# A change to a kernel

A Trainium2 kernel in raw Bass. Each change is traced through the code before it is run; then its result is given, and at the end why.

## The inputs

From the reference program:

~~~python
kernel_name = 'mk_adj_preln_d1_adj_r2_e80e70'
~~~

The reference program's inputs, by name, type and shape:

~~~text
x: float32 [2048, 256]
adj: int32 [2048, 2048]
nodemask: int32 [2048]
L0_gnn_h_target: float32 [2048, 256]
L0_gnn_ln1_scale: float32 [256]
L0_gnn_ln1_bias: float32 [256]
L0_gnn_Wq: float32 [256, 256]
L0_gnn_bq: float32 [256]
L0_gnn_Wk: float32 [256, 256]
L0_gnn_bk: float32 [256]
L0_gnn_Wv: float32 [256, 256]
L0_gnn_bv: float32 [256]
L0_gnn_Wo: float32 [256, 256]
L0_gnn_bo: float32 [256]
L0_gnn_ln2_scale: float32 [256]
L0_gnn_ln2_bias: float32 [256]
L0_gnn_W1: float32 [256, 1024]
L0_gnn_W2: float32 [1024, 256]
~~~

## The kernel

This version passes the check below. Parts that the changes do not touch are left out, as marked.

~~~python
from contextlib import ExitStack
import concourse.bass as bass
from concourse import mybir
ALU = mybir.AluOpType
ACT = mybir.ActivationFunctionType
AX = mybir.AxisListType
F32 = mybir.dt.float32
F32R = mybir.dt.float32r
I32 = mybir.dt.int32
P = 128
N = 2048
D = 256
H = 8
HD = D // H
F = 4 * D
EPS = 1e-5
NEG = 1e30
HUGE = 3e38
QSCALE = -float(HD) ** -0.5
NB = N // P
DC = D // P
FC = F // P
GT = 512
GB = GT // P
NG = N // GT
HG = P // HD
PAIR = 2 * P
NPAIR = N // PAIR
CH = 1024
# ... lines 30 to 37 left out
RING = 3
# ... lines 39 to 44 left out
PR = 4
MR = 16
CR = HG
FR = 4
POOL_LOW = (1, 3)
VECTOR_LOW = tuple(f for f in range(FC) if f not in POOL_LOW)
def program(nc, x, adj, nodemask, h_target, ln1_scale, ln1_bias, Wq, bq, Wk, bk, Wv, bv, Wo, bo,
            ln2_scale, ln2_bias, W1, W2, out):
    with ExitStack() as ctx:
        def sb(name, shape, dt=F32):
            return ctx.enter_context(nc.sbuf_tensor(name, shape, dt))
        def sem(name):
            return ctx.enter_context(nc.semaphore(name))
        parts_scr = nc.dram_tensor("parts_scr", (2, D, N), F32).ap()
        bias_scr = nc.dram_tensor("bias_scr", (D,), F32).ap()
        ctx_scr = nc.dram_tensor("ctx_scr", (D, N), F32).ap()
        ht_scr = nc.dram_tensor("ht_scr", (N, D), F32).ap()
        kst = sb("kst", [P, H, N], F32R)
        qst = sb("qst", [P, 2, H, PAIR], F32R)
        vals = sb("vals", [P, NB, D])
        prob = sb("prob", [P, PR, N])
        probT = sb("probT", [P, 2, NB, PAIR])
        mask = sb("mask", [P, 2, 2, N])
        cpart = sb("cpart", [P, CR, PAIR])
        csum = sb("csum", [P, 2, PAIR])
        cin0 = sb("cin0", [P, DC, GT])
        ident = sb("ident", [P, P])
        part_sel = sb("part_sel", [P, HD])
        head_sel_r = sb("head_sel_r", [H, D], F32R)
        minhalf = sb("minhalf", [P, MR])
        minrow = sb("minrow", [P, MR // 2])
        denrow = sb("denrow", [P, 2, 2, H])
        rden = sb("rden", [P, NB, H])
# ... lines 78 to 85 stand in the diff
        stats = sb("stats", [P, GB, 6])
        mv = sb("mv", [P, 2, GB, 2])
        vareps = sb("vareps", [P, 2, GB])
# ... lines 89 to 95 stand in the diff
        ofs = D + 3 * DC * D
# ... lines 97 to 109 stand in the diff
        ofs = 12 * GB
# ... lines 111 to 119 stand in the diff
        gelh, gell = (k1[:, s * FC * GT:(s + 1) * FC * GT].rearrange("p (c n) -> p c n", c=FC)
                      for s in range(2))
        ofs = 2 * FC * GT
        w12l = k1[:, ofs:ofs + 2 * FC * D].rearrange("p (w n) -> p w n", w=2)
        ofs += 2 * FC * D
        hidTh, hidTl = (k1[:, ofs + s * DC * GT:ofs + (s + 1) * DC * GT].rearrange("p (c n) -> p c n", c=DC)
# ... lines 126 to 128 left out
        ofs += 2 * DC * GT
        rdT = k1[0:H, ofs:ofs + 4 * GT].rearrange("p (g s n) -> p g s n", g=2, s=2)
# ... lines 131 to 143 left out
        score = [ctx.enter_context(nc.psum_tensor(f"score{i}", [P, CH], F32)) for i in range(2)]
        trA = ctx.enter_context(nc.psum_tensor("trA", [P, GT], F32))
        trB = ctx.enter_context(nc.psum_tensor("trB", [P, GT], F32))
        pv = ctx.enter_context(nc.psum_tensor("pv", [P, GT], F32))
        trC = ctx.enter_context(nc.psum_tensor("trC", [P, GT], F32))
        ring = (trA, trB, trC)
        bank = [score[0][:, 0:GT], score[0][:, GT:CH], score[1][:, 0:GT], score[1][:, GT:CH],
                trA[:, :], trB[:, :], pv[:, :], trC[:, :]]
        s_rows = sem("mask_and_biases_loaded")
        s_w1 = sem("ln1_loaded")
        s_wq = sem("query_weights_loaded")
        s_wk = sem("key_weights_loaded")
        s_wv = sem("value_weights_loaded")
# ... lines 157 to 164 stand in the diff
        s_adj0 = sem("adj_loaded0")
        s_adj1 = sem("adj_loaded1")
        s_psel = sem("part_selector_ready")
        s_biases = sem("biases_copied")
        s_zero = sem("constants_zeroed")
        s_const = sem("constants_ready")
        s_stat = sem("stats_taken")
        s_mv1 = sem("moments_x")
# ... lines 173 to 175 left out
        s_relu = sem("relu_done")
        s_xn = sem("normalised")
        s_sc = sem("scaled")
        s_tp = sem("rows_transposed")
        s_tc = sem("transposes_shifted")
        s_prj = sem("projected")
        s_vp = sem("values_projected")
        s_hi = sem("high_part")
# ... lines 184 to 192 stand in the diff
        s_bst = sem("output_bias_stored")
        s_qst = [sem(f"queries_stacked{b}") for b in range(2)]
        s_hts = sem("targets_stored")
        s_htin = sem("targets_loaded")
        s_m0 = sem("first_mask_ready")
# ... lines 198 to 223 left out
        s_hsel = sem("head_selector_ready")
# ... lines 225 to 247 left out
        def rows(a, g):
            return a.rearrange("(b p) d -> p b d", p=P)[:, g * GB:(g + 1) * GB, :]
        def wait(eng, s, value):
            if isinstance(value, int) and value <= 0:
                return
            eng.wait_ge(s, value)
# ... lines 254 to 268 left out
        def wait_emptied(eng, i, at):
            first = isinstance(i, int) and i == 0
            before = at - RING
# ... lines 272 to 277 left out
            wait(eng, s, n if first else (i - 1) * IN_BODY[who] + n)
        block = ctx.enter_context(nc.Block())
        STEPS = [("t", 0)] + [("s", g) for g in range(NG)] + [("t", g) for g in range(1, NG)]
        SOURCES = [k for k, (kind, _) in enumerate(STEPS) if kind == "s"]
        LAST_SOURCE = SOURCES[-1]
        def is_source(k):
            return STEPS[k][0] == "s"
        def sources_until(k):
            return sum(1 for j in SOURCES if j <= k)
        def targets_until(k):
            return k + 1 - sources_until(k)
        def tokens(k):
            return xs[k // NG][:, k % NG * GB:(k % NG + 1) * GB, :]
        def turned(k):
            return turned_ring[:, k % 2, :, :]
        def slice_of(k, c):
            return ((sources_until(k) if is_source(k) else targets_until(k)) - 1) * DC + c
        def split_halves(k, c):
# ... lines 296 to 302 stand in the diff
                mask[:, b, :, :].bitcast(I32),
                adj[bass.ds(pair * PAIR, PAIR), :].rearrange("(b p) n -> p b n", p=P)).then_inc(s, 16)
        def load_queries(sp, pair, b):
            for quad in range(4):
                sp.dma_start(
                    qst[HD * quad:HD * (quad + 1), b, :, :].bitcast(F32),
                    parts_scr[QUADRANTS[quad], :, bass.ds(pair * PAIR, PAIR)].rearrange(
                        "(h d) n -> d h n", d=HD)).then_inc(s_qst[b], 16)
        @block.sync
        def _(sp):
            def load_rows(k):
                kind, g = STEPS[k]
# ... lines 315 to 332 stand in the diff
            for r, b in enumerate((bo, ln1_bias)):
                sp.dma_start(brow[:, r, :], b.rearrange("(a d) -> a d", a=1)).then_inc(s_wb, 16)
# ... lines 335 to 362 stand in the diff
                p, c = v // DC, v % DC
                pair = i * PAIRS_IN_BODY + p
                sp.wait_ge(s_sumc, i * (BU // HG) + v + 1)
                sp.nop(nofuse=True)
                sp.dma_start(ctx_scr[c * P:(c + 1) * P, bass.ds(pair * PAIR, PAIR)],
                             csum[:, v % 2, :]).then_inc(s_cst[v % 2], 16)
            def refill(i, p):
# ... lines 370 to 372 left out
                load_adj(sp, pair + 2, (s_adj0, s_adj1)[p])
# ... lines 374 to 399 left out
            sp.wait_ge(s_bst, 16)
            for dst, v in ((s2_bc, ln2_scale), (b2_bc, ln2_bias), (bo_bc, bias_scr)):
                sp.dma_start(dst, v.rearrange("(a d) -> a d", a=1).to_broadcast([P, D])).then_inc(s_w3, 16)
            sp.wait_ge(s_trA, len(SCALAR_FULLS) * NPAIR * H)
            sp.dma_start(htin, rows(ht_scr, 0)).then_inc(s_htin, 16)
            sp.wait_ge(s_pv, NPAIR * H)
# ... lines 406 to 411 left out
            for g in range(NG):
                if g >= 1:
                    sp.wait_ge(s_out, 16 * g)
                sp.dma_start(xres, rows(x, g)).then_inc(s_xr, 16)
                if g + 1 < NG:
                    sp.wait_ge(s_h2, GB * (g + 1))
                    sp.dma_start(htin, rows(ht_scr, g + 1)).then_inc(s_htin, 16)
                if g + 1 < NG:
                    sp.wait_ge(s_y2, GB * (g + 1))
                    sp.dma_start(rows(out, g), xres).then_inc(s_out, 16)
            for j in range(GB):
                sp.wait_ge(s_y2, GB * (NG - 1) + j + 1)
                sp.dma_start(rows(out, NG - 1)[:, j, :], xres[:, j, :]).then_inc(s_out, 16)
            sp.wait_ge(s_out, 16 * (NG - 1 + GB))
        @block.gpsimd
        def _(pool):
            pool.memset(ident[:], 0.0).then_inc(s_zero, 1)
            pool.memset(head_sel, 0.0).then_inc(s_zero, 1)
            pool.memset(half_neg[:], -0.5).then_inc(s_const, 1)
# ... lines 431 to 437 stand in the diff
                               in_=head_sel.rearrange("h (g d) -> h g d", d=HD),
                               compare_op=ALU.not_equal, fill=1.0, base=0,
                               pattern=[[-1, H], [0, HD]], channel_multiplier=1).then_inc(s_const, 1)
            pool.wait_ge(s_const, 1)
            PIECES = 16
# ... lines 443 to 447 left out
            def root(k):
                g = STEPS[k][1]
                pool.wait_ge(s_mv2, GB * (k + 1))
                if is_source(k):
                    pool.wait_ge(s_mv1, GB * sources_until(k))
                    small(pool.tensor_scalar(eps_x[:, k, :], mv_x[:, k, :, 1], EPS, EPS, ALU.add, ALU.mult))
                    small(pool.tensor_tensor(var_h[:, k, :], mv_h[:, k, :, 1], eps_x[:, k, :], ALU.add))
                else:
                    small(pool.tensor_scalar(var_h[:, k, :], mv_h[:, k, :, 1], EPS, None, ALU.add))
                small(pool.tensor_tensor(root_h[:, k, :], var_h[:, k, :], half_neg[:], ALU.pow))
                if k == 0:
                    pool.wait_ge(s_rowsT, 2)
                small(pool.tensor_tensor(rstd_h[:, k, :], root_h[:, k, :], nmaskf[:, g * GB:(g + 1) * GB], ALU.mult))
                small(pool.tensor_tensor(mean_r[:, k, :], mv_h[:, k, :, 0], rstd_h[:, k, :], ALU.mult))
                pool.tensor_scalar(nbias_h[:, k, :], mean_r[:, k, :], -1.0, None, ALU.mult).then_inc(s_r2, 1)
# ... lines 463 to 470 stand in the diff
                w = 2 * N // PIECES
                a = mask[:, b, :, :].rearrange("p a n -> p (a n)")[:, k * w:(k + 1) * w]
                pool.wait_ge(s, count)
                pool.nop(nofuse=True)
# ... lines 475 to 480 stand in the diff
                    p, j = t // (PCH // 2), t % (PCH // 2)
                    pp = (p - 1) % 2
                    fresh = not (last and p == 1)
                    pool.wait_ge(s_mx, i * BCH + 2 * t + 2)
                    if t >= MR // 2 or not (isinstance(i, int) and i == 0):
# ... lines 486 to 511 left out
            def add_x(g):
                for j in range(GB):
                    pool.wait_ge(s_y1, GB * g + j + 1)
                    pool.wait_ge(s_xr, 16 * (g + 1))
                    pool.tensor_tensor(xres[:, j, :], xres[:, j, :], ht2[:, g % 2 * GB + j, :], ALU.add).then_inc(s_y2, 1)
# ... lines 517 to 527 left out
            low_weights(1, s_w2s)
            for g in range(NG):
                gelu_low(g)
                if g + 1 < NG:
                    norm3(g + 1)
# ... lines 533 to 544 stand in the diff
                    t = tokens(k)[:, j, :]
                    act.activation(t, t, ACT.Identity, bias=nbias_h[:, k, j:j + 1],
                                   scale=rstd_h[:, k, j:j + 1]).then_inc(s_xn, 1)
            def high(k, c):
# ... lines 549 to 586 stand in the diff
                if t % (ROWS * H) == 0:
                    wait(act, s_den, i * PAIRS_IN_BODY + p - 1)
                a = prob[:, (t + PR // 2) % PR, :]
                act.activation(a, a, ACT.Exp, bias=minrow[:, t % (MR // 2):t % (MR // 2) + 1], scale=-1.0,
                               accum_out=denrow[:, p % 2, c, h:h + 1]).then_inc(s_exp, 1)
            def copy_full(i, u, j):
                at = SCALAR_FULLS.index(j)
                if isinstance(i, int) and i == 0 and u == 0 and at == 0:
                    act.wait_ge(s_hts, 16 * NG)
                    act.wait_ge(s_tp, DC * len(STEPS))
                if at == 0:
                    wait(act, s_pv, i * BU + u - 1)
                wait(act, s_trA, (i * BU + u) * len(SCALAR_FULLS) + at + 1)
                c, b = j // 4, j % 4 * 4
                act.activation(
                    probT[:, u % 2, b:b + 4, c * P:(c + 1) * P],
                    ring[ring_index(u, j) % RING][:].rearrange("p (s t) -> p s t", t=P), ACT.Copy).then_inc(s_evA, 1)
            def copy_context(i, u):
                wait(act, s_pv, i * BU + u + 1)
                if u % HG == 0:
                    wait(act, s_sum, i * (BU // HG) + u // HG)
                act.activation(cpart[:, u % CR, :], pv[:, 0:PAIR], ACT.Copy).then_inc(s_ctx, 1)
# ... lines 609 to 630 left out
            def copy_rden(g):
                act.wait_ge(s_rt, g + 1)
                b = g if g < 2 else 4 + g
                act.activation(rdT[:, g % 2, 0, :], bank[b][0:H, :], ACT.Copy).then_inc(s_rtc, 1)
# ... lines 635 to 644 left out
            def mask3(g):
                for j in range(GB):
# ... lines 647 to 649 left out
                    act.activation(ht2[:, g % 2 * GB + j, :], hid[:, j, :], ACT.Copy,
                                   scale=nmaskf[:, g * GB + j:g * GB + j + 1]).then_inc(s_n3, 1)
            def copy3(g):
                for c in range(DC):
# ... lines 654 to 657 left out
                    act.activation(hidTh[:, c, :], bank[2 + c], ACT.Copy).then_inc(s_c3, 1)
            def gelu(g):
                for f in range(FC):
# ... lines 661 to 663 left out
                    for dst in (gel[:, f, :], gelh[:, f, :]):
                        act.activation(dst, bank[4 + f % 2], ACT.Gelu_apprx_tanh).then_inc(s_g, 1)
# ... lines 666 to 675 left out
        def _(dve):
            count = [0]
            def moments(k, src_stats, dst, s_dst):
                for j in range(GB):
                    dve.bn_stats(src_stats[:, j, :], tokens(k)[:, j, :]).then_inc(s_stat, 1)
                count[0] += GB
                dve.wait_ge(s_stat, count[0])
                for j in range(GB):
                    dve.bn_aggr(dst[:, k, j, :], src_stats[:, j, :]).then_inc(s_dst, 1)
            def moments_x(k):
                n = sources_until(k)
                dve.wait_ge(s_xin[k], 16)
# ... lines 688 to 767 stand in the diff
                if isinstance(i, int) and i == 0 and u == 0 and at == 0:
                    dve.wait_ge(s_hts, 16 * NG)
                    dve.wait_ge(s_tp, DC * len(STEPS))
                if at == 0:
                    wait(dve, s_pv, i * BU + u - 1)
                wait(dve, s_trD, (i * BU + u) * len(VECTOR_FULLS) + at + 1)
                c, b = j // 4, j % 4 * 4
# ... lines 775 to 777 left out
            def masked_min(i, n):
                t, half = n // 2, n % 2
                p, c = n // PCH, (n % UCH) // 2
                if n % PCH == 0:
                    if isinstance(i, int) and i == 0 and n == 0:
                        dve.wait_ge(s_m0, 1)
                    else:
                        dve.wait_ge(s_m, 16 * (i * PAIRS_IN_BODY + n // PCH))
                if isinstance(i, int) and i == 0 and n == PR:
                    dve.wait_ge(s_hts, 16 * NG)
                    dve.wait_ge(s_tp, DC * len(STEPS))
                dve.wait_ge(s_qk, i * BCH + n + 1)
                dve.nop(nofuse=True)
                dve.tensor_tensor_reduce(
                    out=prob[:, (t + PR // 2) % PR, half * CH:(half + 1) * CH], in0=score[n % 2][:],
                    in1=mask[:, p % 2, c, half * CH:(half + 1) * CH], scale=1.0, scalar=HUGE,
                    op0=ALU.add, op1=ALU.min, accum_out=minhalf[:, n % MR:n % MR + 1]).then_inc(s_mx, 1)
            def copy_sum(i, v):
                wait(dve, s_sum, i * (BU // HG) + v + 1)
                wait(dve, s_cst[v % 2], 16 * (i * (BU // HG // 2) + v // 2))
                dve.tensor_copy(csum[:, v % 2, :], ring[sum_index(v) % RING][:, 0:PAIR]).then_inc(s_sumc, 1)
            def denominators(i, p):
                pair = i * PAIRS_IN_BODY + p
                wait(dve, s_exp, (pair + 1) * ROWS * H)
# ... lines 802 to 832 left out
            def normalise(g):
                dve.wait_ge(s_cin[g], 16)
                for c in range(DC):
                    dve.wait_ge(s_rb, DC * g + c + 1)
                    dve.tensor_tensor(cins[g][:, c, :], bank[2 + c], cins[g][:, c, :],
                                      ALU.mult).then_inc(s_cn, 1)
            def middle(g):
# ... lines 840 to 875 left out
                for j in range(GB):
                    dve.wait_ge(s_n1, GB * g + j + 1)
                    dve.scalar_tensor_tensor(hid[:, j, :], hid[:, j, :], rstd[:, b, j:j + 1], b2_bc,
                                             ALU.mult, ALU.add).then_inc(s_n2, 1)
            def back(g, j):
                if g >= 0:
                    dve.wait_ge(s_f2, GB * g + j + 1)
                    r = ht2[:, g % 2 * GB + j, :]
                    dve.tensor_tensor(r, bank[6 + j % 2][:, 0:D], r, ALU.add).then_inc(s_y1, 1)
# ... lines 885 to 906 left out
            for g in range(NG):
# ... lines 908 to 912 left out
                if g + 2 < NG:
                    normalise(g + 2)
                for j in range(GB - 1):
                    back(g, j)
                if g + 1 < NG:
                    hidden_low(g + 1)
                back(g, GB - 1)
# ... lines 920 to 935 stand in the diff
            def project(k, m):
                w = wqkv[:, 1 if is_source(k) else 0, :, :]
                if k == 0:
# ... lines 939 to 948 stand in the diff
                n = sources_until(k) - 1
                if n == 0:
                    pe.wait_ge(s_wv, 16)
                wait(pe, s_ve, 2 * (n - 1) + half + 1)
                for j in (2 * half, 2 * half + 1):
                    for c in range(DC):
                        mm = pe.matmul(bank[4 + half][:, j % 2 * D:(j % 2 + 1) * D],
# ... lines 956 to 998 stand in the diff
                for k in range(CH // GT):
                    at = half * CH + k * GT
                    mm = pe.matmul(score[n % 2][:, k * GT:(k + 1) * GT],
                                   qst[:, p % 2, h, c * P:(c + 1) * P], kst[:, h, at:at + GT],
                                   start=True, stop=True)
                mm.then_inc(s_qk, 1)
# ... lines 1005 to 1010 stand in the diff
                wait_emptied(pe, i, at if isinstance(i, int) and i == 0 else ring_index(u + BU, j))
                dst = ring[at % RING]
                for b in range(4):
                    col = (j % 4 * 4 + b) * P
                    mm = pe.transpose(dst[:, b * P:(b + 1) * P], prob[:, (t + PR // 2) % PR, col:col + P], ident[:])
                mm.then_inc(mine, 1)
            def context(i, u):
                h = u % H
                wait(pe, s_evD, (i * BU + u + 1) * len(VECTOR_FULLS))
                wait(pe, s_evA, (i * BU + u + 1) * len(SCALAR_FULLS))
                wait(pe, s_ctx, i * BU + u)
                for k in range(NB // HG):
                    for j in range(HG):
                        sblk = HG * k + j
                        mm = pe.matmul(pv[HD * j:HD * (j + 1), 0:PAIR], vals[:, sblk, h * HD:(h + 1) * HD],
                                       probT[:, u % 2, sblk, :], start=(k == 0), stop=(k == NB // HG - 1))
                mm.then_inc(s_pv, 1)
            def sum_parts(i, v):
                wait(pe, s_ctx, i * BU + HG * (v + 1))
                at = sum_index(v)
                if isinstance(i, int) and i == TRIPS:
                    wait(pe, s_sumc, i * (BU // HG) + v)
                else:
                    wait_emptied(pe, i, at if isinstance(i, int) else sum_index(v + BU // HG))
                for j in range(HG):
                    mm = pe.matmul(ring[at % RING][HD * j:HD * (j + 1), 0:PAIR], part_sel[:], cpart[:, j, :],
                                   start=True, stop=True)
                mm.then_inc(s_sum, 1)
            def step(i, w, first, over):
                def due(lag):
                    return not (first and w < lag) and not (over and w >= lag)
                if due(0):
                    if w % H == 0:
                        pe.wait_ge(s_qst[w // H], 64 * (i + 1))
# ... lines 1045 to 1061 left out
                if due(1):
                    turn_probs(i, w - 1, 6)
                if due(0):
                    scores(i, UCH * w + 3)
                if due(1):
# ... lines 1067 to 1076 stand in the diff
                for w in range(BU):
                    step(i, w, False, False)
            def turn_rden(g):
                b = g if g < 2 else 4 + g
                for j in range(GB):
                    mm = pe.transpose(bank[b][0:H, j * P:(j + 1) * P], rden[:, g * GB + j, :], ident[:])
                mm.then_inc(s_rt, 1)
            def spread(g):
# ... lines 1085 to 1088 left out
                for c in range(DC):
                    for part in range(2):
                        mm = pe.matmul(bank[2 + c], head_sel_r[:, c * P:(c + 1) * P], rdT[:, g % 2, part, :],
                                       start=(part == 0), stop=(part == 1))
                    mm.then_inc(s_rb, 1)
            def project_out(g):
# ... lines 1095 to 1100 left out
                for j in range(GB):
                    for c in range(DC):
                        mm = pe.matmul(bank[j // 2][:, D * (j % 2):D * (j % 2) + D],
                                       cins[g][:, c, j * P:(j + 1) * P], wo[:, c, :],
                                       start=(c == 0), stop=(c == DC - 1))
                    mm.then_inc(s_wo, 1)
            for w in range(SUM_LAG + 1):
                step(TRIPS, w, False, True)
                if w == STEP_TURN:
                    pe.wait_ge(s_mx, NPAIR * PCH)
                    pe.wait_ge(s_hsel, 1)
# ... lines 1112 to 1121 left out
            def turn3(g):
                for c in range(DC):
                    for j in range(GB):
# ... lines 1125 to 1128 left out
                        mm = pe.transpose(bank[2 + c][:, j * P:(j + 1) * P],
# ... lines 1130 to 1136 left out
            def ffn1(g):
# ... lines 1138 to 1140 left out
                for f in range(FC):
                    if g * FC + f >= 2:
                        pe.wait_ge(s_g, 2 * (g * FC + f - 1))
                    for c in range(DC):
                        at = slice(f * P, (f + 1) * P)
                        mm = split_products(bank[4 + f % 2], (w1h[:, c, at], w1l[:, c, at]),
                                            (hidTh[:, c, :], hidTl[:, c, :]), c == 0, c == DC - 1)
                    mm.then_inc(s_f1, 1)
            def ffn2(g, js):
# ... lines 1150 to 1153 left out
                for j in js:
                    if GB * g + j >= 2:
                        pe.wait_ge(s_y1, GB * g + j - 1)
                    for f in range(FC):
# ... lines 1158 to 1162 left out
                        at = slice(j * P, (j + 1) * P)
                        mm = split_products(bank[6 + j % 2][:, 0:D],
# ... lines 1165 to 1201 left out
~~~

## The check

Each version is built for the chip and then run in the instruction-level simulator with its race detector on. The run must end, and the outputs must be finite and agree with the reference within bounds. A version can fail by a data race, a semaphore race, a deadlock, NaN or inf, wrong values, a read of memory that it has not written, or a refusal by the build. The simulator fills memory that was never written with NaN and refuses most reads of bytes that still belong to an earlier tile. The race detector takes semaphore waits and drains, with what follows from them, as order. Queue order serves between TensorE's matmuls and transposes, except in the row-tile case below; on another engine it does not order a compute instruction's write after an earlier compute instruction's read, whatever the distance. It also counts as data races, when nothing orders them, two engines on one PSUM bank and 32-partition quadrant, reads included; two matmuls from different row tiles of one tiling mode into one bank and quadrant; and two Pool instructions in which different Q7 cores both read or both write the same 16 partitions, the cores being counted from each operand's start partition. A wait on an engine's compute instruction covers its earlier compute instructions. Most reads of SBUF or PSUM bytes last written under another tensor's name are refused, padding included.

## Change 1, to the kernel above

~~~diff
--- before.py
+++ after.py
@@ -78,8 +78,8 @@
         half_neg = sb("half_neg", [P, GB])
         nmask_i = sb("nmask_i", [NB, P], I32)
         nmask_r = sb("nmask_r", [NB, P])
-        bias_r = sb("bias_r", [4 * DC, P])
-        bias_c = sb("bias_c", [P, 2 * DC])
+        bias_r = sb("bias_r", [5 * DC, P])
+        bias_c = sb("bias_c", [P, 3 * DC])
         nmaskf = sb("nmaskf", [P, NB])
         kbias = sb("kbias", [P, DC])
         qbias_s = sb("qbias_s", [P, DC])
@@ -89,7 +89,7 @@
         rstd = sb("rstd", [P, 2, GB])
         xs = [prob[:, 0:2, :].rearrange("p a (b d) -> p (a b) d", d=D), probT[:, 0, :, :]]
         turned_ring = prob[:, 2, :].rearrange("p (r c n) -> p r c n", r=2, c=DC)
-        mask_bc = prob[:, 3, :]
+        mask_i = prob[:, 3, :].bitcast(I32)
         spare = probT[:, 1, :, :].rearrange("p b t -> p (b t)")
         s1_bc = spare[:, 0:D]
         wqkv = spare[:, D:D + 3 * DC * D].rearrange("p (w c n) -> p w c n", w=3, c=DC)
@@ -97,13 +97,16 @@
         wo_early = spare[:, ofs:ofs + DC * D].rearrange("p (c n) -> p c n", c=DC)
         ofs += DC * D
         brow = spare[0:1, ofs:ofs + 3 * D].rearrange("p (r n) -> p r n", r=3)
-        cspare = cpart[:, :, :].rearrange("p r t -> p (r t)")
-        head_sel = cspare[0:H, D:2 * D]
+        ofs += 3 * D
+        head_sel = spare[0:H, ofs:ofs + D]
+        ofs += D
+        small_f = spare[:, ofs:NB * PAIR]
+        rest_bm = [csum[:, :, :].rearrange("p r t -> p (r t)"), cin0[:, 0, :], cin0[:, 1, :],
+                   cpart[:, 0:2, :].rearrange("p r t -> p (r t)")]
+        bias_m = [[prob[:, 3, g * GT:(g + 1) * GT] for g in range(NG)], rest_bm]
         ring_hl = mask[:, 1, :, :].rearrange("p a n -> p (a n)").bitcast(F32R).rearrange(
             "p (r s n) -> p r s n", r=FR, s=2)
         kring = qst[:, :, :, :].rearrange("p b h t -> p (b h t)").rearrange("p (r s n) -> p r s n", r=FR, s=2)
-        stackers = kst[:, H - 2:H, N - GT:N].rearrange("p a (b s m) -> p a b s m", b=2, s=2)
-        small_f = cin0[:, :, :].rearrange("p c n -> p (c n)")
         NS = 2 * NG
         stats_x = small_f[:, 0:6 * GB].rearrange("p (b s) -> p b s", s=6)
         stats_h = small_f[:, 6 * GB:12 * GB].rearrange("p (b s) -> p b s", s=6)
@@ -111,9 +114,9 @@
         mv_x, mv_h = (small_f[:, ofs + a * NS * GB * 2:ofs + (a + 1) * NS * GB * 2].rearrange(
             "p (k b s) -> p k b s", k=NS, s=2) for a in range(2))
         ofs += 4 * NS * GB
-        eps_x, var_h, root_h, rstd_h, mean_r, nbias_h = (
+        eps_x, var_h, root_h, rstd_h, mean_r, nbias_h, nmean_x = (
             small_f[:, ofs + a * NS * GB:ofs + (a + 1) * NS * GB].rearrange("p (k b) -> p k b", k=NS)
-            for a in range(6))
+            for a in range(7))
         w12 = mask[:, 0, :, :]
         w12h = qst[:, :, :, :].rearrange("p b h t -> p b (h t)")
         k1 = kst[:, :, :].rearrange("p h n -> p (h n)")
@@ -157,8 +160,11 @@
         s_wb = sem("bias_rows_loaded")
         s_wqs = sem("query_weights_scaled")
         s_mbi = sem("mask_spread_loaded")
-        s_mb = sem("mask_spread_as_float")
+        s_mb = sem("masked_bias_ready")
+        s_neg = sem("mean_negated")
         s_ident = sem("identity_ready")
+        s_brow = sem("bias_columns_loaded")
+        s_browT = sem("bias_columns_turned")
         s_rowsf = sem("mask_as_float")
         s_rowsT = sem("mask_and_biases_turned")
         s_xin = [sem(f"group_loaded{g}") for g in range(2 * NG)]
@@ -184,9 +190,7 @@
         s_lo = sem("low_part")
         s_ve = sem("values_copied")
         s_parts = [sem(f"parts_stored{r}") for r in range(FR)]
-        s_sel = sem("spreader_ready")
-        s_stk = sem("keys_spread")
-        s_kst = sem("keys_stacked")
+        s_kst = [sem(f"keys_stacked{g}") for g in range(NG)]
         s_bo = sem("value_bias_projected")
         s_bo1 = sem("output_bias_added")
         s_bo2 = sem("output_bias_ready")
@@ -296,7 +300,10 @@
             return (kring if is_source(k) else ring_hl)[:, slice_of(k, c) % FR, :, :]
         def stored_until(n):
             return [len([q for q in range(n) if q % FR == r]) for r in range(FR)]
+        def projection(k, m):
+            return bank[(2, 6)[k % 2] + m]
         QUADRANTS = (0, 0, 1, 1)
+        KEY_QUADRANTS = (0, 1, 0, 1)
         def load_adj(sp, pair, s):
             b = 0 if s is s_adj0 else 1
             sp.dma_start(
@@ -315,18 +322,18 @@
                 sp.dma_start(tokens(k), rows(x if kind == "s" else h_target, g)).then_inc(s_xin[k], 16)
             def load_weights(j, w, s):
                 sp.dma_start(wqkv[:, j, :, :], w.rearrange("(c p) n -> p c n", p=P)).then_inc(s, 16)
+            sp.dma_start(nmask_i[:], nodemask.rearrange("(b p) -> b p", p=P)).then_inc(s_rows, 16)
             load_rows(0)
             load_rows(1)
-            sp.dma_start(nmask_i[:], nodemask.rearrange("(b p) -> b p", p=P)).then_inc(s_rows, 16)
-            for r, b in enumerate((bq, bk, ln1_bias, bv)):
-                sp.dma_start(bias_r[DC * r:DC * (r + 1), :], b.rearrange("(c p) -> c p", p=P)).then_inc(s_rows, 16)
-            sp.dma_start(s1_bc, ln1_scale.rearrange("(a d) -> a d", a=1).to_broadcast([P, D])).then_inc(s_w1, 16)
+            for r, b in enumerate((bq, bk, ln1_bias, bv, ln1_scale)):
+                sp.dma_start(bias_r[DC * r:DC * (r + 1), :], b.rearrange("(c p) -> c p", p=P)).then_inc(s_brow, 16)
             load_weights(0, Wq, s_wq)
-            sp.dma_start(mask_bc.bitcast(I32), nodemask.rearrange("(a n) -> a n", a=1).to_broadcast([P, N])
+            sp.dma_start(mask_i, nodemask.rearrange("(a n) -> a n", a=1).to_broadcast([P, N])
                          ).then_inc(s_mbi, 16)
             load_rows(2)
             load_weights(1, Wk, s_wk)
             load_weights(2, Wv, s_wv)
+            sp.dma_start(s1_bc, ln1_scale.rearrange("(a d) -> a d", a=1).to_broadcast([P, D])).then_inc(s_w1, 16)
             load_rows(3)
             load_rows(4)
             sp.dma_start(wo_early, Wo.rearrange("(c p) n -> p c n", p=P)).then_inc(s_wb, 16)
@@ -335,28 +342,44 @@
             load_adj(sp, 0, s_adj0)
             for k in range(NG + 1, len(STEPS)):
                 load_rows(k)
-            sp.wait_ge(s_bo2, 1)
-            sp.dma_start(bias_scr.rearrange("(a d) -> a d", a=1), brow[:, 2, :]).then_inc(s_bst, 16)
-            def store_target(k):
+            def stack_keys(k):
                 g = STEPS[k][1]
-                sp.wait_ge(s_sc, GB * (k + 1))
-                sp.dma_start(rows(ht_scr, g), tokens(k)).then_inc(s_hts, 16)
+                r = slice_of(k, 0) % FR
+                sp.wait_ge(s_lo, DC * (k + 1))
+                for hh in range(HG):
+                    for quad in range(4):
+                        sp.dma_start(
+                            kst[HD * quad:HD * (quad + 1), hh:H:HG, g * GT:(g + 1) * GT].bitcast(F32),
+                            kring[HD * hh:HD * (hh + 1), r:r + DC, KEY_QUADRANTS[quad], :].bitcast(F32)
+                        ).then_inc(s_kst[g], 16)
+            def store_queries(k):
+                g = STEPS[k][1]
                 for c in range(DC):
                     sp.wait_ge(s_lo, DC * k + c + 1)
-                    sp.wait_ge(s_hi, DC * k + c + 1)
                     sp.dma_start(
                         parts_scr[:, c * P:(c + 1) * P, g * GT:(g + 1) * GT].rearrange("s p n -> p s n"),
                         split_halves(k, c).bitcast(F32)).then_inc(s_parts[slice_of(k, c) % FR], 16)
+            def store_target(k):
+                sp.wait_ge(s_sc, GB * targets_until(k))
+                sp.dma_start(rows(ht_scr, STEPS[k][1]), tokens(k)).then_inc(s_hts, 16)
+            store_queries(0)
+            for k in SOURCES:
+                stack_keys(k)
             store_target(0)
-            sp.wait_ge(s_stk, H * (NG - 1))
+            for g in range(0, NG, 2):
+                sp.wait_ge(s_kst[g], 16 * 4 * HG)
             for r, n in enumerate(stored_until(DC)):
                 wait(sp, s_parts[r], 16 * n)
             load_queries(sp, 0, 0)
             for k in range(LAST_SOURCE + 1, len(STEPS)):
+                store_queries(k)
                 store_target(k)
+            sp.wait_ge(s_bo2, 1)
+            sp.dma_start(bias_scr.rearrange("(a d) -> a d", a=1), brow[:, 2, :]).then_inc(s_bst, 16)
             for r, n in enumerate(stored_until(DC * NG)):
                 sp.wait_ge(s_parts[r], 16 * n)
-            sp.wait_ge(s_stk, H * NG)
+            for g in range(1, NG, 2):
+                sp.wait_ge(s_kst[g], 16 * 4 * HG)
             load_adj(sp, 1, s_adj1)
             load_queries(sp, 1, 1)
             def store(i, v):
@@ -431,7 +454,7 @@
             pool.wait_ge(s_zero, 1)
             pool.affine_select(out=ident[:], in_=ident[:], compare_op=ALU.not_equal, fill=1.0, base=0,
                                pattern=[[-1, P]], channel_multiplier=1).then_inc(s_ident, 1)
-            pool.wait_ge(s_rows, 16 * 5)
+            pool.wait_ge(s_rows, 16)
             pool.tensor_scalar(nmask_r[:], nmask_i[:], 1.0, None, ALU.is_equal).then_inc(s_rowsf, 1)
             pool.wait_ge(s_zero, 2)
             pool.affine_select(out=head_sel.rearrange("h (g d) -> h g d", d=HD),
@@ -463,8 +486,8 @@
             def scale(k):
                 if k == 0:
                     pool.wait_ge(s_w1, 16)
-                for j in range(GB):
-                    pool.wait_ge(s_xn, GB * k + j + 1)
+                pool.wait_ge(s_tp, DC * (k + 1))
+                for j in range(GB):
                     t = tokens(k)[:, j, :]
                     pool.tensor_tensor(t, t, s1_bc, ALU.mult).then_inc(s_sc, 1)
             def convert(b, k, s, count):
@@ -475,6 +498,9 @@
                 pool.tensor_scalar(a, a.bitcast(I32), 0.0, NEG, ALU.is_equal, ALU.mult).then_inc(s_m, 1)
             for k in range(len(STEPS)):
                 root(k)
+                if k == SOURCES[1]:
+                    scale(0)
+            for k in range(LAST_SOURCE + 1, len(STEPS)):
                 scale(k)
             def body(i, last):
                 for t in range(BCH // 2):
@@ -533,12 +559,16 @@
                 add_x(g)
         @block.scalar
         def _(act):
-            act.wait_ge(s_rowsT, 1)
-            act.activation(qbias_s[:], bank[7][:, NB:NB + DC], ACT.Copy, scale=QSCALE).then_inc(s_biases, 1)
-            act.activation(kbias[:], bank[7][:, NB + DC:NB + 2 * DC], ACT.Copy).then_inc(s_biases, 1)
-            act.activation(bias_c[:], bank[7][:, NB + 2 * DC:NB + 4 * DC], ACT.Copy).then_inc(s_biases, 1)
-            act.wait_ge(s_wq, 16)
-            act.activation(wqkv[:, 0, :, :], wqkv[:, 0, :, :], ACT.Copy, scale=QSCALE).then_inc(s_wqs, 1)
+            act.wait_ge(s_browT, 1)
+            act.activation(qbias_s[:], bank[6][:, 0:DC], ACT.Copy, scale=QSCALE).then_inc(s_biases, 1)
+            act.activation(kbias[:], bank[6][:, DC:2 * DC], ACT.Copy).then_inc(s_biases, 1)
+            act.activation(bias_c[:], bank[6][:, 2 * DC:5 * DC], ACT.Copy).then_inc(s_biases, 1)
+            def relu(k):
+                n = sources_until(k)
+                act.wait_ge(s_neg, n)
+                for j in range(GB):
+                    t = tokens(k)[:, j, :]
+                    act.activation(t, t, ACT.Relu, bias=nmean_x[:, k, j:j + 1]).then_inc(s_relu, 1)
             def normalise(k):
                 act.wait_ge(s_r2, k + 1)
                 for j in range(GB):
@@ -549,38 +579,35 @@
                 act.wait_ge(s_prj, DC * k + c + 1)
                 before = slice_of(k, c) - FR
                 if before >= 0 and is_source(k):
-                    act.wait_ge(s_stk, HG * (before + 1))
+                    act.wait_ge(s_kst[before // DC], 16 * 4 * HG)
                 elif before >= 0:
                     act.wait_ge(s_parts[before % FR], 16 * (before // FR + 1))
-                act.activation(split_halves(k, c)[:, 0, :], bank[2 + c], ACT.Identity,
+                act.activation(split_halves(k, c)[:, 0, :], projection(k, c), ACT.Identity,
                                bias=(kbias if is_source(k) else qbias_s)[:, c:c + 1]).then_inc(s_hi, 1)
-            def copy_stacked(k, heads):
-                at = STEPS[k][1] * GT
-                for h in heads:
-                    act.wait_ge(s_stk, H * (sources_until(k) - 1) + h + 1)
-                    act.activation(kst[:, h, at:at + GT], bank[6 + h % 2], ACT.Copy).then_inc(s_kst, 1)
             def copy_values(k, half):
                 at = STEPS[k][1] * GB + 2 * half
                 act.wait_ge(s_vp, 2 * (sources_until(k) - 1) + half + 1)
                 act.activation(vals[:, at:at + 2, :], bank[4 + half].rearrange("p (b d) -> p b d", d=D),
                                ACT.Copy).then_inc(s_ve, 1)
             normalise(0)
+            act.wait_ge(s_wq, 16)
+            act.activation(wqkv[:, 0, :, :], wqkv[:, 0, :, :], ACT.Copy, scale=QSCALE).then_inc(s_wqs, 1)
             normalise(1)
+            relu(2)
             for k in range(len(STEPS)):
-                after_source = k >= 1 and is_source(k - 1)
                 high(k, 0)
-                if after_source:
-                    copy_stacked(k - 1, (4, 5))
                 high(k, 1)
-                if after_source:
-                    copy_stacked(k - 1, (6, 7))
-                if k + 2 < len(STEPS):
+                if k in SOURCES:
+                    normalise(k + 1)
+                if 1 <= k <= 2:
+                    relu(k + 2)
+                if k == LAST_SOURCE:
                     normalise(k + 2)
                 if is_source(k):
                     copy_values(k, 0)
-                    copy_stacked(k, (0, 1))
                     copy_values(k, 1)
-                    copy_stacked(k, (2, 3))
+                if k == LAST_SOURCE:
+                    normalise(k + 3)
             def exps(i, t):
                 p, c, h = t // (ROWS * H), t % ROWS, t // ROWS % H
                 wait(act, s_nm, i * (BCH // 2) + t + 1)
@@ -688,80 +715,93 @@
                 if n > 1:
                     dve.wait_ge(s_mv1, GB * (n - 1))
                 moments(k, stats_x, mv_x, s_mv1)
-            def moments_h(k):
-                n = sources_until(k)
-                if is_source(k):
-                    dve.wait_ge(s_mv1, GB * n)
+                dve.wait_ge(s_mv1, GB * n)
+                if k == SOURCES[0]:
                     for j in range(GB):
                         t = tokens(k)[:, j, :]
                         dve.tensor_scalar(t, t, mv_x[:, k, j, 0:1], 0.0, ALU.subtract, ALU.max).then_inc(s_relu, 1)
-                    dve.wait_ge(s_relu, GB * n)
+                else:
+                    dve.tensor_scalar(nmean_x[:, k, :], mv_x[:, k, :, 0], -1.0, None, ALU.mult).then_inc(s_neg, 1)
+            def moments_h(k):
+                if is_source(k):
+                    dve.wait_ge(s_relu, GB * sources_until(k))
                 else:
                     dve.wait_ge(s_xin[k], 16)
                 if k >= 1:
                     dve.wait_ge(s_mv2, GB * k)
                 moments(k, stats_h, mv_h, s_mv2)
+            def masked_bias(g):
+                if g == 0:
+                    dve.wait_ge(s_mbi, 16)
+                    dve.wait_ge(s_biases, 3)
+                for c in reversed(range(DC)):
+                    dve.tensor_scalar(bias_m[c][g], mask_i[:, g * GT:(g + 1) * GT], 1.0, bias_c[:, c:c + 1],
+                                      ALU.is_equal, ALU.mult).then_inc(s_mb, 1)
             def shift(k):
                 g = STEPS[k][1]
+                dve.wait_ge(s_mb, DC * (g + 1))
                 for c in range(DC):
                     dve.wait_ge(s_tp, DC * k + c + 1)
                     if k >= 2 and c == 0:
                         dve.wait_ge(s_prj, DC * (k - 1))
                         wait(dve, s_vp, 2 * sources_until(k - 2))
-                    dve.scalar_tensor_tensor(turned(k)[:, c, :], mask_bc[:, g * GT:(g + 1) * GT], bias_c[:, c:c + 1],
-                                             bank[c], ALU.mult, ALU.add).then_inc(s_tc, 1)
+                    dve.scalar_tensor_tensor(turned(k)[:, c, :], bank[c], bias_c[:, 2 * DC + c:2 * DC + c + 1],
+                                             bias_m[c][g], ALU.mult, ALU.add).then_inc(s_tc, 1)
             def low(k):
                 for c in range(DC):
                     dve.wait_ge(s_hi, DC * k + c + 1)
                     halves = split_halves(k, c)
-                    dve.scalar_tensor_tensor(halves[:, 1, :], bank[2 + c],
+                    dve.scalar_tensor_tensor(halves[:, 1, :], projection(k, c),
                                              (kbias if is_source(k) else qbias_s)[:, c:c + 1],
                                              halves[:, 0, :].bitcast(F32), ALU.add, ALU.subtract).then_inc(s_lo, 1)
             def output_bias():
                 dve.wait_ge(s_wb, 48)
                 dve.wait_ge(s_bo, 1)
-                dve.tensor_tensor(brow[:, 2, :], bank[6][0:1, 0:D], brow[:, 0, :], ALU.add).then_inc(s_bo1, 1)
+                dve.tensor_tensor(brow[:, 2, :], bank[4][0:1, 0:D], brow[:, 0, :], ALU.add).then_inc(s_bo1, 1)
                 dve.wait_ge(s_bo1, 1)
                 dve.tensor_tensor(brow[:, 2, :], brow[:, 2, :], brow[:, 1, :], ALU.add).then_inc(s_bo2, 1)
             dve.wait_ge(s_rowsT, 1)
-            dve.wait_ge(s_biases, 3)
             dve.tensor_copy(nmaskf[:], bank[7][:, 0:NB]).then_inc(s_rowsT, 1)
-            dve.wait_ge(s_const, 2)
-            dve.tensor_copy(head_sel_r[:], head_sel).then_inc(s_hsel, 1)
             moments_h(0)
             moments_x(1)
             moments_h(1)
-            dve.wait_ge(s_mbi, 16)
-            dve.tensor_scalar(mask_bc, mask_bc.bitcast(I32), 1.0, None, ALU.is_equal).then_inc(s_mb, 1)
-            dve.wait_ge(s_mb, 1)
+            masked_bias(0)
             shift(0)
             moments_x(2)
+            shift(1)
             moments_h(2)
-            shift(1)
-            dve.tensor_scalar(kst[:, H - 2:H, N - GT:N].rearrange("p a (c m) -> p a c m", m=P),
-                              ident[:].unsqueeze(1).unsqueeze(1).to_broadcast([P, 2, 4, P]), 0.0, None,
-                              ALU.mult).then_inc(s_sel, 1)
-            dve.wait_ge(s_sel, 1)
-            for hh in range(HG):
-                for part in range(2):
-                    to = stackers[:, hh // 2, hh % 2, part, :].rearrange("p (a b d) -> p a b d", a=2, b=2)
-                    dve.tensor_copy(to[:, :, part, :], ident[:, HD * hh:HD * (hh + 1)].unsqueeze(1).to_broadcast(
-                        [P, 2, HD])).then_inc(s_sel, 1)
+            low(0)
+            moments_x(3)
+            low(1)
+            masked_bias(1)
+            shift(2)
+            moments_h(3)
+            moments_x(4)
+            low(2)
+            masked_bias(2)
+            shift(3)
+            moments_h(4)
+            moments_h(5)
+            low(3)
+            masked_bias(3)
+            shift(4)
+            moments_h(6)
+            moments_h(7)
+            low(4)
+            dve.wait_ge(s_const, 2)
+            dve.tensor_copy(head_sel_r[:], head_sel).then_inc(s_hsel, 1)
             dve.tensor_reduce(part_sel[:], ident[:].rearrange("p (j d) -> p d j", d=HD), AX.X,
                               ALU.add).then_inc(s_psel, 1)
+            shift(5)
             output_bias()
-            for k in range(len(STEPS)):
-                low(k)
-                if k + 3 < len(STEPS) and is_source(k + 3):
-                    moments_x(k + 3)
-                if k >= 1 and k + 1 < len(STEPS):
-                    shift(k + 1)
-                if k + 3 < len(STEPS):
-                    moments_h(k + 3)
-                if k == LAST_SOURCE + 1:
-                    dve.wait_ge(s_adj0, 16)
-                    m0 = mask[:, 0, :, :].rearrange("p a n -> p (a n)")
-                    dve.tensor_scalar(m0, m0.bitcast(I32), 0.0, NEG, ALU.is_equal, ALU.mult).then_inc(s_m0, 1)
+            dve.wait_ge(s_adj0, 16)
+            m0 = mask[:, 0, :, :].rearrange("p a n -> p (a n)")
+            dve.tensor_scalar(m0, m0.bitcast(I32), 0.0, NEG, ALU.is_equal, ALU.mult).then_inc(s_m0, 1)
+            shift(6)
+            low(5)
+            shift(7)
+            low(6)
+            low(7)
             dve.wait_ge(s_prj, DC * len(STEPS))
             def copy_full(i, u, j):
                 at = VECTOR_FULLS.index(j)
@@ -920,16 +960,16 @@
         @block.tensor
         def _(pe):
             pe.wait_ge(s_ident, 1)
-            pe.wait_ge(s_rows, 16 * 5)
             pe.wait_ge(s_rowsf, 1)
-            pe.transpose(bank[7][:, 0:NB], nmask_r[:], ident[0:NB, 0:NB])
-            pe.transpose(bank[7][:, NB:NB + 4 * DC], bias_r[:], ident[0:4 * DC, 0:4 * DC]).then_inc(s_rowsT, 1)
+            pe.transpose(bank[7][:, 0:NB], nmask_r[:], ident[0:NB, 0:NB]).then_inc(s_rowsT, 1)
+            pe.wait_ge(s_brow, 16 * 5)
+            pe.transpose(bank[6][:, 0:5 * DC], bias_r[:], ident[0:5 * DC, 0:5 * DC]).then_inc(s_browT, 1)
             def turn(k):
                 for c in range(DC):
                     wait(pe, s_tc, DC * (k - 1) + c + 1)
                     for j in range(GB):
                         if c == 0:
-                            pe.wait_ge(s_sc, GB * k + j + 1)
+                            pe.wait_ge(s_xn, GB * k + j + 1)
                         mm = pe.transpose(bank[c][:, j * P:(j + 1) * P], tokens(k)[:, j, c * P:(c + 1) * P],
                                           ident[:])
                     mm.then_inc(s_tp, 1)
@@ -939,10 +979,12 @@
                     pe.wait_ge(s_wqs, 1)
                 if k == SOURCES[0]:
                     pe.wait_ge(s_wk, 16)
-                wait(pe, s_lo, DC * (k - 1) + m + 1)
+                    pe.wait_ge(s_rowsT, 2)
+                    pe.wait_ge(s_biases, 3)
+                wait(pe, s_lo, DC * (k - 2) + m + 1)
                 for c in range(DC):
                     pe.wait_ge(s_tc, DC * k + c + 1)
-                    mm = pe.matmul(bank[2 + m], w[:, c, m * P:(m + 1) * P], turned(k)[:, c, :],
+                    mm = pe.matmul(projection(k, m), w[:, c, m * P:(m + 1) * P], turned(k)[:, c, :],
                                    start=(c == 0), stop=(c == DC - 1))
                 mm.then_inc(s_prj, 1)
             def project_values(k, half):
@@ -956,43 +998,37 @@
                                        turned(k)[:, c, j * P:(j + 1) * P],
                                        wqkv[:, 2, c, :], start=(c == 0), stop=(c == DC - 1))
                 mm.then_inc(s_vp, 1)
-            def stack(k, heads):
-                n = sources_until(k) - 1
-                for h in heads:
-                    pe.wait_ge(s_lo, DC * k + h // HG + 1)
-                    if n == 0 and h == 0:
-                        pe.wait_ge(s_sel, 1 + 2 * HG)
-                        pe.wait_ge(s_bo1, 1)
-                    wait(pe, s_kst, H * n + h - 1)
-                    for part in range(2):
-                        mm = pe.matmul(bank[6 + h % 2], stackers[:, h % HG // 2, h % 2, part, :],
-                                       split_halves(k, h // HG)[:, part, :], start=(part == 0), stop=(part == 1))
-                    mm.then_inc(s_stk, 1)
             def output_bias():
                 pe.wait_ge(s_wb, 48)
-                pe.wait_ge(s_biases, 3)
+                pe.wait_ge(s_ve, 2 * NG)
                 for c in range(DC):
-                    mm = pe.matmul(bank[6][0:1, 0:D], bias_c[:, DC + c:DC + c + 1], wo_early[:, c, :],
+                    mm = pe.matmul(bank[4][0:1, 0:D], bias_c[:, DC + c:DC + c + 1], wo_early[:, c, :],
                                    start=(c == 0), stop=(c == DC - 1))
                 mm.then_inc(s_bo, 1)
             turn(0)
-            for k in range(len(STEPS)):
-                after_source = k >= 1 and is_source(k - 1)
+            project(0, 0)
+            project(0, 1)
+            turn(1)
+            project(1, 0)
+            project(1, 1)
+            project_values(1, 0)
+            turn(2)
+            project_values(1, 1)
+            for k in SOURCES[1:]:
                 project(k, 0)
-                if after_source:
-                    stack(k - 1, (4, 5))
                 project(k, 1)
-                if after_source:
-                    stack(k - 1, (6, 7))
-                if k == 0:
-                    output_bias()
-                if k + 1 < len(STEPS):
-                    turn(k + 1)
-                if is_source(k):
-                    project_values(k, 0)
-                    stack(k, (0, 1))
-                    project_values(k, 1)
-                    stack(k, (2, 3))
+                turn(k + 1)
+                project_values(k, 0)
+                project_values(k, 1)
+            project(5, 0)
+            turn(6)
+            project(5, 1)
+            output_bias()
+            project(6, 0)
+            turn(7)
+            project(6, 1)
+            project(7, 0)
+            project(7, 1)
             def scores(i, n):
                 p, h, c, half = n // PCH, n // UCH % H, (n % UCH) // 2, n % 2
                 wait(pe, s_mx, i * BCH + n - 1)
@@ -1005,6 +1041,9 @@
             def turn_probs(i, u, j):
                 mine, who = (s_trD, VECTOR_FULLS) if j in VECTOR_FULLS else (s_trA, SCALAR_FULLS)
                 t = ROWS * u + j // 4
+                if isinstance(i, int) and i == 0 and u == 0 and j == 0:
+                    pe.wait_ge(s_lo, len(STEPS) * DC)
+                    pe.wait_ge(s_ve, 2 * NG)
                 if j % 4 == 0:
                     wait(pe, s_exp, i * (BCH // 2) + t + 1)
                 at = ring_index(u, j)
@@ -1067,10 +1106,12 @@
                     turn_probs(i, w - 1, 7)
                 if due(0):
                     turn_probs(i, w, 0)
-            pe.wait_ge(s_lo, len(STEPS) * DC)
-            pe.wait_ge(s_ve, 2 * NG)
+            pe.wait_ge(s_tc, len(STEPS) * DC)
+            pe.wait_ge(s_lo, (len(STEPS) - 1) * DC)
+            pe.wait_ge(s_bo1, 1)
             pe.wait_ge(s_psel, 1)
-            pe.wait_ge(s_kst, H * NG)
+            for g in range(NG):
+                pe.wait_ge(s_kst[g], 16 * 4 * HG)
             for w in range(BU):
                 step(0, w, True, False)
             with pe.Fori(1, TRIPS) as i:
~~~

### Trace

Step 1. The diff, in order.
- `bias_r` grows to 10 rows and `bias_c` to 6 columns.
- `mask_bc` becomes `mask_i`, an I32 view of `prob[:, 3, :]`.
- `head_sel` and `small_f` move into `spare` (`probT[:, 1]`). `bias_m` is laid over `prob[:, 3]`, `csum`, `cin0` and `cpart`. `stackers` goes.
- `nmean_x` is added. New semaphores are `s_neg`, `s_brow`, `s_browT` and four `s_kst`; `s_sel` and `s_stk` go.
- `projection` alternates banks 2/3 and 6/7.
- Sync: load order changes, `stack_keys` builds `kst` by DMA, and the stores are reordered.
- Pool: `scale` now waits on `s_tp`.
- Scalar: biases come from bank 6, `relu` is new, and the normalise order changes.
- Vector: `masked_bias`, a new `shift`, and a hand-unrolled order.
- Tensor: `turn` waits on `s_xn`, the `stack` matmuls go, and the output bias moves to bank 4.

Step 2. Sizes. `STEPS` is k=0 target 0, k=1..4 sources 0..3, k=5..7 targets 1..3. In `spare`, the offsets are 256 + 1536 + 512 + 768 + 256 = 3328 of 4096, so `small_f` has 768 words. It needs 48 + 128 + 7·32 = 400. Each entry of `rest_bm` has 512 words, as `GT` asks. The space holds.

Step 3. Start-up. The mask load gives `s_rows` 16, then `s_rowsf` 1, then the transpose into bank 7 and `s_rowsT` 1. The five bias loads give `s_brow` 80, equal to `16 * 5`. The second transpose raises `s_browT`, and three Scalar copies raise `s_biases` to 3. Could bank 6 be overwritten by `projection(1, 0)` too early? `project` at `SOURCES[0]` has `pe.wait_ge(s_biases, 3)` and `s_rowsT` 2, so both reads are over.

Step 4. `stack_keys`. The destination is `kst[32 rows, hh:H:HG, 512]`, shape [32, 2, 512]. The source is `kring[32 rows, r:r + DC, quadrant, :]`, also [32, 2, 512], with r = 0, 2, 0, 2. Partitions come from dim 0 on both sides. Each group makes 4·4 DMAs, 256 increments, and every wait asks `16 * 4 * HG` = 256. Slot reuse by source 2 (k=3) has `before` = 0, so it waits on `s_kst[0]`. The counts agree, and a full total is the only value used.

Step 5. Vector up to its first new work. `moments_h(0)` needs `s_xin[0]`. `moments_x(1)` waits `s_mv1` 4 before its four in-place relus, which raise `s_relu` to 4. `moments_h(1)` waits `s_relu` 4. Nothing there depends on later Vector work, so `masked_bias(0)` is reached with `s_mbi` 16 and `s_biases` 3.

Step 6. `masked_bias(0)`, run by hand. `for c in reversed(range(DC))` gives c=1, then c=0.
- c=1 reads `mask_i[:, 0:512]` and writes `csum`.
- c=0 reads `mask_i[:, 0:512]` and writes `bias_m[0][0]`, which is `prob[:, 3, 0:512]`.

`mask_i` is `prob[:, 3, :].bitcast(I32)`, so the c=0 output is exactly the bytes that the c=1 instruction reads. Is anything between them? The loop body holds only the `tensor_scalar` with `.then_inc(s_mb, 1)`. The two waits stand before the loop, for g=0 only. `dve.wait_ge(s_mb, DC * (g + 1))` stands in `shift`, after both. The check says that queue order on an engine other than TensorE does not order a write after an earlier read. The read by c=1 and the write by c=0 are therefore unordered: likely a data race. The c=0 instruction's own in-place read and write is not at issue. Groups 1, 2 and 3 repeat the pattern.

Step 7. Does the existing code treat such a pair as needing a wait? `moments` for n=2 is preceded by `dve.wait_ge(s_mv1, GB * (n - 1))`, which orders the rewrite of `stats_x` after the `bn_aggr` reads on the same engine. `masked_bias` has no such line, and the reversal fixes issue order only.

Step 8. `s_neg` counts. `moments_x(1)` takes the `SOURCES[0]` branch and does not touch `s_neg`. `moments_x(2)` raises it to 1, `moments_x(3)` to 2, `moments_x(4)` to 3. On Scalar, `relu(2)` has `n = sources_until(k)` = 2 and runs `act.wait_ge(s_neg, n)`, so it needs 2. Vector's order is `moments_x(2)`, `shift(1)`, `moments_h(2)`, `low(0)`, `moments_x(3)`. `moments_h(2)` waits `s_relu` at `GB * 2` = 8, which has only 4 until `relu(2)` runs. `relu(2)` waits for `moments_x(3)`, which is queued behind `moments_h(2)`. This is a cycle. Even without it, `relu(4)` would need 4 where the total is 3.

Step 9. Which comes first in time? The pair of Step 6 is executed before `shift(0)`; the stall of Step 8 begins at `moments_h(2)`, after `shift(0)`, `moments_x(2)` and `shift(1)`. `masked_bias(0)` depends on no `s_neg` value, since `normalise(0)` and `normalise(1)` precede `relu(2)` on Scalar and Vector waits on none of them by then. The pair of Step 6 is met earlier.

Step 10. Remaining places.
- `shift` takes `bank[c]` as its one PSUM tensor and `bias_m` from SBUF, which is legal for VectorE. `s_mb` is 2 per group, matching `DC * (g + 1)`.
- `projection(k, m)` reuses a bank pair after two steps; the wait `s_lo` at `DC * (k - 2) + m + 1` covers the last reader.
- `output_bias` on bank 4 waits `s_ve` 8, after every value copy.
- `scale(0)` waits `s_tp` 2, so the turned reads of those tokens are finished.

Step 11. Two faults are found: the unordered read and write of `prob[:, 3, 0:512]` in `masked_bias(0)`, and the later cycle through `s_neg` and `s_relu`. The first is executed well before the second can stall anything, so a data race is the forecast. A hang is the alternative if the detector does not report that pair before the run stops.

Verdict before the run: it fails with a data race (chance of passing: 2 in 100).

### Result

The version deadlocked.

~~~text
DeadlockException: Deadlock detected!
simulate(): machine quiescent with 49 timeline(s) still parked — deadlock:
  core 0 I-1379: parked on SemWait { wait: SyncWait { sync_type: semaphore, id: 109, ant_name: Some("mean_negated"), wait_mode: sem_ge_imm, wait_value: Some(2), wait_reg: None }, receive_overhead_ns: 8 }
  core 0 I-2612: parked on SemWait { wait: SyncWait { sync_type: semaphore, id: 134, ant_name: Some("relu_done"), wait_mode: sem_ge_imm, wait_value: Some(8), wait_reg: None }, receive_overhead_ns: 11 }
[cut]
~~~

## Trying a fix

Step 8: I-1379 is `relu(2)` at `mean_negated` 2, I-2612 `moments_h(2)` at `relu_done` 8; the rest is cut. `relu` must not count source 0. Step 6's pair needs a wait too, and `brow`'s late DMA read needs `s_bst` before `copy_full` rewrites `probT[:, 1]`.

~~~diff
--- before.py
+++ after.py
@@ -566,5 +566,5 @@
             def relu(k):
                 n = sources_until(k)
-                act.wait_ge(s_neg, n)
+                act.wait_ge(s_neg, n - 1)
                 for j in range(GB):
                     t = tokens(k)[:, j, :]
@@ -736,4 +736,5 @@
                     dve.wait_ge(s_biases, 3)
                 for c in reversed(range(DC)):
+                    wait(dve, s_mb, DC * g + DC - 1 - c)
                     dve.tensor_scalar(bias_m[c][g], mask_i[:, g * GT:(g + 1) * GT], 1.0, bias_c[:, c:c + 1],
                                       ALU.is_equal, ALU.mult).then_inc(s_mb, 1)
@@ -1043,4 +1044,5 @@
                 t = ROWS * u + j // 4
                 if isinstance(i, int) and i == 0 and u == 0 and j == 0:
+                    pe.wait_ge(s_bst, 16)
                     pe.wait_ge(s_lo, len(STEPS) * DC)
                     pe.wait_ge(s_ve, 2 * NG)
~~~

The `s_neg` waits become 1, 2 and 3, each raised before the Vector instruction that needs the relus. The `s_mb` waits ask 2g and 2g + 1, already issued by then. The `s_bst` store depends on `s_bo2` and the target stores, none of which needs `turn_probs`, so no new cycle arises. A race through a left-out line, or wrong values in the new key layout, remains possible. Passing is the likelier outcome. Chance of passing: 77 in 100.

The patched version passed the check.

The run confirms the `s_neg` arithmetic: the wait cycle is gone and the outputs agree, though the patched version was not run on a chip. The other two hunks follow from the check's rules and the printed lines. The first line cures the hang. The `s_bst` wait stands at u=0, while `brow` is overwritten only at u=1, so it comes earlier than the order needs.

## Why change 1 failed

A `wait_ge` passes only if enough increments arrive, so none of those it counts may depend on work that the waiter must first release.

Before the change, Vector ran the relus of every source itself, just ahead of the `s_relu` wait in `moments_h`, so no other engine's count stood between them.

A chip would hang too: the debugging page of the Trainium skill lists an unsatisfiable set of semaphore waits among the usual causes of hangs.

The trace in hindsight. Step 8 found the true fault, with the right counts of `s_neg` and `s_relu`. Steps 9 and 11 ranked the race of Step 6 above it, so the verdict named the wrong failure.

Step 6 applied the check's rule to the pair in `masked_bias`, and by that rule the pair is unordered. `masked_bias(0)` precedes `moments_h(2)` on Vector, and the failing run reported the deadlock, not that pair. The patched version puts a wait between the two instructions, so its pass does not show whether the detector would accept them without it. What proved false is the forecast of Step 11.

The trace also missed a place that the patched version guards. `brow` lies in `probT[:, 1]`, its store to `bias_scr` is now issued after the last `store_target`, and no printed wait of the failing version keeps `copy_full` at u=1 from overwriting it before `s_bst` reaches 16. The added wait in `turn_probs` orders that. The failing run stopped before `copy_full`, so it does not show whether the overlap would have been reported, and whether it is harmless on a chip was not run.

To carry over. When some members of a series take another branch and skip a semaphore, recount every wait on that semaphore from the increments really made. Then check that no increment a wait counts stands behind an instruction that needs the waiter.
